# A change to a kernel

A Trainium2 kernel in raw Bass. Each change is traced through the code before it is run; then its result is given, and at the end why.

## The inputs

From the reference program:

~~~python
kernel_name = 'mk_sandwich_d1_jaxref_r4_8b3aa0'
~~~

The reference program's inputs, by name, type and shape:

~~~text
L0_attn_x: float32 [4, 1024, 256]
L0_attn_Wq: float32 [256, 256]
L0_attn_bq: float32 [256]
L0_attn_Wk: float32 [256, 256]
L0_attn_bk: float32 [256]
L0_attn_Wv: float32 [256, 256]
L0_attn_bv: float32 [256]
L0_attn_Wp: float32 [256, 256]
L0_attn_bp: float32 [256]
L0_ffn_w1_w: float32 [1024, 256]
L0_ffn_w1_s: float32 [1024]
L0_ffn_w2_w: float32 [1024, 256]
L0_ffn_w2_s: float32 [1024]
L0_ffn_h1_w: float32 [1024, 1024]
L0_ffn_h1_s: float32 [1024]
L0_ffn_h2_w: float32 [1024, 1024]
L0_ffn_h2_s: float32 [1024]
L0_ffn_w3_w: float32 [256, 1024]
L0_ffn_w3_s: float32 [256]
~~~

## The kernel

This version passes the check below. Parts that the changes do not touch are left out, as marked.

~~~python
from contextlib import ExitStack
from dataclasses import dataclass
import concourse.bass as bass
from concourse import mybir
F32 = mybir.dt.float32
F32R = mybir.dt.float32r
BF16 = mybir.dt.bfloat16
I32 = mybir.dt.int32
ACT = mybir.ActivationFunctionType
ALU = mybir.AluOpType
AX = mybir.AxisListType
P = 128
BATCH, SEQ, DIM = 4, 1024, 256
HEADS, HEAD_DIM = 16, 16
HIDDEN = 1024
# ... lines 16 to 21 left out
HT = HIDDEN // P
QUAD = 4
QUADS = BATCH * HEADS // QUAD
ST = SEQ // P
# ... lines 26 to 33 left out
QUADS_OF_BATCH = HEADS // QUAD
BATCH_BLOCKS = SEQ // BLK
HALVES = QUADS * BATCH_BLOCKS
TURNS_OF_BATCH = QUADS_OF_BATCH * BATCH_BLOCKS * ST
# ... lines 38 to 68 left out
LAYERS, HK, HM = 2, HT // 2, HIDDEN // 2
HB = BLK // 2
SUM_KINDS = ("S3", "S1", "S2", "S4")
SUM_UNITS = LAYERS * HK * len(SUM_KINDS)
STREAMED = ("S2", "S3", "S4")
SUM_TURNS = (2, 3, 4, 5, 10, 11, 12, 13, 18, 19, 20, 21, 25, 27, 29, 31, 37, 38, 41, 42, 45, 47, 48, 52, 54, 55, 56, 57, 58,
# ... lines 75 to 169 left out
def layer(nc, x, attn_w, attn_wT, attn_b, attn_b_rows, ffn_w, ffn_s, ffn_s3, out):
    dram = {}
    def scratch(name, shape, dt):
        dram[name] = nc.dram_tensor(name, shape, dt, kind="Internal").ap()
# ... lines 174 to 179 left out
    sum_scr = scratch("sum_scr", (LAYERS * len(STREAMED), P, HK * HM), F32)
    inv_scr = scratch("inv_scr", (HEADS, BLK), F32)
    with ExitStack() as keep, ExitStack() as until_ffn:
# ... lines 183 to 226 left out
            zn=sb("zn", [P, TILES, DIM], F32),
# ... lines 228 to 236 left out
        attention(nc, c, qk_scr, v_scr, m_scr, y_scr, ffn_w, w_scr, sum_scr, W, quads, first, x, tail_in, inv_scr, spent)
        until_ffn.close()
        tail_ffn(nc, x, y_scr, sum_scr, inv_scr, c, W, tail_in, out)
# ... lines 240 to 633 left out
def attention(nc, const, qk_scr, v_scr, m_scr, y_scr, ffn_w, w_scr, sum_scr, W, quads, first, x, tail_in, inv_scr, spent):
# ... lines 635 to 643 left out
    y_hi, y_lo, zn = x_hi, x_lo, tail_in.zn
    part_hi, part_lo = tail_in.y, tail_in.sums
    with ExitStack() as ctx:
# ... lines 647 to 651 left out
        UNITS_OF_BATCH = PAIRS * TURNS_OF_BATCH
        TURNS = BATCH * TURNS_OF_BATCH
# ... lines 654 to 736 left out
        proj_done = sem("at_proj_done")
        x1_steps = sem("at_x1_steps")
        sum_made = sem("sum_made")
        sum_checked = sem("sum_checked")
        sum_stored = [sem(f"sum_stored{i}") for i in range(3)]
# ... lines 742 to 745 left out
        PROJECTED = BATCH_BLOCKS * (BATCH - 1)
        LN_ALL = PROJECTED + 2
# ... lines 748 to 752 left out
        def sum_at(j):
            n = j % 6 if j < SUM_UNITS // 2 else j % 4
            if n < 2:
                return qk[n][:, :]
            if n < 4:
                return v_aug[:, :, :, :, :].rearrange("p q t j n -> p (q t j n)")[:, (n - 2) * HM:(n - 1) * HM]
            return xb[:, :, :].rearrange("p t c -> p (t c)")[:, (n - 4) * HM:(n - 3) * HM]
        def wait_sum_stores(eng, pairs):
            for r in range(3):
                n = len(range(r, pairs, 3))
                if n:
                    eng.wait_ge(sum_stored[r], 32 * n)
        def quarter_of_w(l, kt, m, k):
            at = H_AT[l] + (k * HK + kt) * HIDDEN + m * HM
            return W[:, at:at + HM].bitcast(F32)
# ... lines 768 to 771 left out
        def _(sp):
# ... lines 773 to 775 left out
                    at = hh * HALF + STACK
                    sp.dma_start(q_st[u][at:at + 2, :, :].bitcast(F32), m_scr[:, g * QUAD:(g + 1) * QUAD, :]
                                 .rearrange("s (j h) t -> h s j t", h=2)[hh]).then_inc(done, 16)
            def most_of_rows(b):
                g = b * QUADS_OF_BATCH
                if b == 0:
                    sp.wait_ge(stored, 16 * REST_STORES)
                    sp.wait_ge(first.v_stored, 16 * (BATCH_BLOCKS + 1))
                sp.wait_ge(loaded[0], loads_of(g))
                sp.wait_ge(m_loaded[0], m_loads_of(g))
                sp.wait_ge(shift_stored, 16 * (b + 1))
                with sp.Fori(0, QUADS_OF_BATCH) as i:
                    sp.wait_ge(mx_turned[b], i + 1)
                    load_stacks(sp, qk_scr, q_st[0], k_st[0], i + g, mx_loaded[b])
                    sp.wait_ge(mx_split[b], 3 * (i + 1) + 1)
                    sp.dma_start(m_rows[bass.ds(i * N + g * N, N), :, :], m_part[:, :, :].bitcast(F32))\
                        .then_inc(mx_stored[b], 16)
                sp.wait_ge(mx_stored[b], 16 * (QUADS_OF_BATCH + 1))
                load_stacks(sp, qk_scr, q_st[0], k_st[0], g, mx_loaded[b])
                load_shift(g, mx_loaded[b])
            def to_scratch(i):
                sp.dma_start(w_scr[:, i * W_CHUNK:(i + 1) * W_CHUNK],
                             ffn_w[:, i * W_CHUNK:(i + 1) * W_CHUNK]).then_inc(w_in_scr, 16)
            def load_w(i):
                sp.wait_ge(w_in_scr, 16 * (i + 1))
                sp.dma_start(W[:, i * W_CHUNK:(i + 1) * W_CHUNK].bitcast(F32),
                             w_scr[:, i * W_CHUNK:(i + 1) * W_CHUNK]).then_inc(w_loaded, 16)
                if i + 1 < QUADS:
                    to_scratch(i + 1)
            def store_y(n):
                g, tb = divmod(n, BATCH_BLOCKS)
                sp.wait_ge(y_copied, n + 1)
                sp.dma_start(y_scr[g * P:(g + 1) * P, tb * BLK:(tb + 1) * BLK], y_sb[tb][:, :])\
                    .then_inc(y_stored[tb], 16)
            def load_xb(n):
                if n:
                    sp.wait_ge(x_turned, CT * n)
                sp.dma_start(xb[:, :, :], x_blk[BATCH_BLOCKS + n]).then_inc(xb_loaded, 16)
            def store_part(b, u, n, m):
                slot = m % 2
                sp.wait_ge(lo_done, QK * n + m + 1)
                for s, src in enumerate((part_hi, part_lo)):
                    sp.dma_start(qk_rows[s, m // CT, b, m % CT, :, u * BLK:(u + 1) * BLK], src[:, slot, :])\
                        .then_inc(part_stored[slot], 16)
            def store_v(b, u, n):
                sp.wait_ge(v_biased, n + 1)
                sp.dma_start(v_rows[b, :, :, TILES * u:TILES * (u + 1), :].rearrange("q p s n -> p q (s n)"),
                             v_aug[:, :, :, :, :].rearrange("p q t j n -> p q (t j n)")).then_inc(v_stored, 16)
            def store_shift(b):
                sp.wait_ge(shift_done, b)
                sp.dma_start(m_scr[0, b * HEADS:(b + 1) * HEADS], shift[:, :].bitcast(F32)).then_inc(shift_stored, 16)
            def load_first_shift(b):
                for hh in range(2):
                    at = hh * HALF + STACK
                    sp.dma_start(q_st[0][at:at + 1, :, :].bitcast(F32),
                                 shift[hh * PAIRS:(hh + 1) * PAIRS, :].bitcast(F32)).then_inc(m_loaded[0], 16)
            def load_first_quad(b):
                for i in range(2):
                    sp.wait_ge(part_stored[i], 16 * 2 * (QK // 2) * BATCH_BLOCKS * b)
                load_stacks(sp, qk_scr, q_st[0], k_st[0], b * QUADS_OF_BATCH, loaded[0])
                for hh in range(2):
                    at = hh * HALF + STACK + 1
                    sp.dma_start(q_st[0][at:at + 1, :, :].bitcast(F32),
                                 m_scr[1:2, b * HEADS + hh * PAIRS:b * HEADS + (hh + 1) * PAIRS, :]).then_inc(m_loaded[0], 16)
            def projected(b, t):
                for u, n, at in blocks_of(b):
                    for m in range(QK):
                        if t == at.qk[m] + 1:
                            store_part(b, u, n, m)
                    if t == at.turn[1] + 1 and n + 1 < PROJECTED:
                        load_xb(n + 1)
                    if t == at.v[1] + 4:
                        store_v(b, u, n)
                    if u == BATCH_BLOCKS - 1:
                        if t == at.qk[QK - 1] + 5:
                            load_first_quad(b)
                        if t == at.v[1] + 5:
                            sp.wait_ge(v_stored, 16 * BATCH_BLOCKS * b)
                            load_v(sp, v_scr, quads, b * QUADS_OF_BATCH, 0)
                if t == AT_SPREAD + 1:
# ... lines 856 to 872 stand in the diff
                    load_few_sums(sp, y_scr, few_sums, 0, 0, few_loaded)
                    load_tail_y(sp, y_scr, tail_in, 0, 0)
                if t == 24:
                    sp.wait_ge(tail_in.inverted, 1)
                    store_inverses(sp, inv_scr, few_sums, inv_stored)
                    sp.wait_ge(inv_stored, 16)
                    spread_inverses(sp, inv_scr, tail_in)
                if t == 26:
                    sp.dma_start(tail_in.x1[:, :, :], x_blk[0]).then_inc(tail_in.x_loaded[0], 16)
            load_xb(0)
            for u in range(BATCH_BLOCKS):
                sp.dma_start(v_rows[0, :, :, TILES * u:TILES * (u + 1), :].rearrange("q p s n -> p q (s n)"),
                             first.v_aug[u][:, :, :, :, :].rearrange("p q t j n -> p q (t j n)")).then_inc(first.v_stored, 16)
            sp.dma_start(m_scr[0, 0:HEADS], shift[:, :].bitcast(F32)).then_inc(shift_stored, 16)
            for s in range(2):
                for u in range(BATCH_BLOCKS):
                    sp.dma_start(qk_pairs[s, 0, 1, :, :, u * BLK:(u + 1) * BLK],
                                 first.part[s][u][:, 2:4, :].bitcast(F32)).then_inc(stored, 16)
            for b in range(BATCH):
                if b:
                    sp.wait_ge(flag_set, b)
                wide = sp.value_load(const.wide_range[:, b:b + 1], min_val=0, max_val=1)
                with sp.If(wide):
                    most_of_rows(b)
                if b == 0:
                    sp.wait_ge(first.v_stored, 16 * (BATCH_BLOCKS + 1))
                    load_quad(sp, qk_scr, v_scr, quads, 1, 1)
                    to_scratch(0)
                    sp.wait_ge(shift_stored, 16)
                    load_shift(1, m_loaded[1])
                for t in range(TURNS_OF_BATCH):
                    turn = b * TURNS_OF_BATCH + t
                    if turn > ST and turn % ST == LAG - 1:
                        n = turn // ST - 1
                        store_y(n)
                        g = n // BATCH_BLOCKS + 2
                        if n % BATCH_BLOCKS and g < QUADS and g % QUADS_OF_BATCH:
                            load_quad(sp, qk_scr, v_scr, quads, g, g % 2)
                            sp.wait_ge(shift_stored, 16 * (g // QUADS_OF_BATCH + 1))
                            load_shift(g, m_loaded[g % 2])
                    if b + 1 < BATCH:
                        projected(b + 1, t)
                    else:
                        prepared(t)
                    if t in AT_W:
                        if turn == AT_W[0]:
                            sp.wait_ge(stored, 16 * REST_STORES)
                        load_w(len(AT_W) * b + AT_W.index(t))
            store_y(HALVES - 1)
            wait_sum_stores(sp, SUM_UNITS // 2)
        @block.gpsimd
        def _(pool):
            def ln_rstd(n):
                pool.wait_ge(var_done, TILES * (n + 1))
                pool.tensor_tensor(std[:, :], mean_var[:, :, 1], eps_row[:, :], ALU.add).then_inc(std_done, 1)
                pool.wait_ge(std_done, n + 1)
                pool.tensor_tensor(rstd[:, :], std[:, :], power[:, :], ALU.pow).then_inc(rstd_done, 1)
            def bias_v(n):
                pool.wait_ge(v_read, CT * (n + 1))
                pool.tensor_tensor(v_aug[:, :, :, :, 0:HEAD_DIM], v_aug[:, :, :, :, 0:HEAD_DIM],
                                   v_shaped(const.bias_row, TILES), ALU.add).then_inc(v_biased, 1)
# ... lines 934 to 939 stand in the diff
            for s in mx_stored:
                pool.sem_inc(s, 16)
            pool.memset(eps_row[:, :], EPS).then_inc(set_done, 1)
            pool.memset(power[:, :], -0.5).then_inc(set_done, 1)
            pool.memset(half[:, :], 0.5).then_inc(set_done, 1)
            pool.memset(ones[:, :], 1.0).then_inc(set_done, 1)
            pool.memset(v_aug[:, :, :, :, HEAD_DIM:], 1.0).then_inc(set_done, 1)
            pool.wait_ge(set_done, 5)
            for b in range(1, BATCH):
                for u in range(BATCH_BLOCKS):
                    n = BATCH_BLOCKS * (b - 1) + u
# ... lines 951 to 958 stand in the diff
                if b:
                    pe.wait_ge(probs_ready, b * UNITS_OF_BATCH)
                with pe.Fori(0, QUADS_OF_BATCH) as i:
                    pe.wait_ge(mx_loaded[b], 16 * STACK_LOADS * (i + 1))
                    for a in range(N):
                        j, t = divmod(a, ST)
                        pe.wait_ge(mx_reduced[b], i * N + max(a - 2, 0) + 1)
                        for h in range(2):
                            rows = slice((j % 2) * HALF, (j % 2) * HALF + STACK)
                            mm = pe.matmul(s_ps[a % 3][:, h, :], q_st[0][rows, j // 2, t * P:(t + 1) * P],
                                           k_st[0][rows, j // 2, h * BLK:(h + 1) * BLK], start=True, stop=True)
                        mm.then_inc(mx_scored[b], 1)
                    pe.wait_ge(mx_reduced[b], (i + 1) * N + 1)
                    pe.wait_ge(mx_split[b], 3 * i + 1)
                    pe.transpose(turned_ps, row_top[:, :], ident[:, :]).then_inc(mx_turned[b], 1)
                pe.wait_ge(mx_loaded[b], 16 * (STACK_LOADS * (QUADS_OF_BATCH + 1) + 2))
                pe.wait_ge(mx_split[b], 3 * QUADS_OF_BATCH + 1)
            def scores(turn):
                n, s = divmod(turn, ST)
                g, tb = divmod(n, BATCH_BLOCKS)
                u = g % 2
                if s == 0 and tb == 0:
                    pe.wait_ge(loaded[u], loads_of(g))
                    pe.wait_ge(m_loaded[u], m_loads_of(g))
                for pp in range(PAIRS):
                    a = PAIRS * turn + pp
                    if a >= 3:
                        pe.wait_ge(probs_ready, a - 2)
                    for hh in range(2):
                        rows = slice(hh * HALF, hh * HALF + STACK_M)
                        i = pe.matmul(s_ps[a % 3][:, hh, :], k_st[u][rows, pp, s * P:(s + 1) * P],
                                      q_st[u][rows, pp, tb * BLK:(tb + 1) * BLK], start=True, stop=True)
                    i.then_inc(scored, 1)
            def pv(turn):
                n, s = divmod(turn, ST)
                g = n // BATCH_BLOCKS
                pe.wait_ge(probs_ready, PAIRS * (turn + 1))
                if turn == 0:
                    pe.wait_ge(first.v_loaded, 16 * BATCH_BLOCKS)
                if s == 0 and n:
                    pe.wait_ge(y_copied, n)
                for j in range(QUAD):
                    i = pe.matmul(y_ps[32 * j:32 * j + VCOLS, :], v_st[g % 2][:, s, VCOLS * j:VCOLS * (j + 1)],
                                  probs[(PAIRS * turn + j // 2) % PROBS][:, j % 2, :],
                                  start=(s == 0), stop=(s == ST - 1), tile_position=(0, 32 * j))
                i.then_inc(pv_done, 1)
            def turn_x(b, u, n, c):
                pe.wait_ge(norm_done, TILES * (n + 1))
                if c:
                    pe.wait_ge(x_read, CT * n + 1)
                elif u:
                    pe.wait_ge(norms_read, n)
                elif b > 1:
                    pe.wait_ge(column_done, 2 * (b - 1))
                for t in range(TILES):
                    i = pe.transpose(p_ps[:, t * P:(t + 1) * P], xb[:, t, c * P:(c + 1) * P], ident[:, :])
                i.then_inc(x_turned, 1)
            def project_qk(n, m):
                pe.wait_ge(x_read, CT * (n + 1))
                if m:
                    pe.wait_ge(qk_read, QK * n + m)
                for c in range(CT):
                    w = signs[:, m // CT, c, (m % CT) * P:(m % CT + 1) * P]
                    pe.matmul(p_ps[:, :], w, x_hi[:, c, :], start=(c == 0), stop=False)
                    i = pe.matmul(p_ps[:, :], w, x_lo[:, c, :], start=False, stop=(c == CT - 1))
                i.then_inc(qk_done, 1)
            def project_v(n, i):
                if i:
                    pe.wait_ge(v_read, CT * n + i)
                else:
                    pe.wait_ge(qk_read, QK * (n + 1))
                for a in range(TILES // CT):
                    t = i * (TILES // CT) + a
                    for c in range(CT):
                        pe.matmul(tokens_ps[:, a, :], x_hi[:, c, t * P:(t + 1) * P], signs[:, 2, c, :],
                                  start=(c == 0), stop=False)
                        mm = pe.matmul(tokens_ps[:, a, :], x_lo[:, c, t * P:(t + 1) * P], signs[:, 2, c, :],
                                       start=False, stop=(c == CT - 1))
                mm.then_inc(v_done, 1)
            def sum_squares(n):
# ... lines 1039 to 1081 left out
            def turn_x1(c):
                pe.wait_ge(norm_done, TILES * LN_ALL)
                if c:
                    pe.wait_ge(x_read, CT * PROJECTED + 1)
# ... lines 1086 to 1088 left out
            def turn_bits():
                pe.wait_ge(bits_done, 1)
                pe.wait_ge(x_read, CT * (PROJECTED + 1))
# ... lines 1092 to 1099 left out
            for b in range(BATCH):
# ... lines 1101 to 1107 left out
                for t in range(TURNS_OF_BATCH):
                    turn = b * TURNS_OF_BATCH + t
# ... lines 1110 to 1127 left out
        def _(dve):
# ... lines 1129 to 1165 left out
            def ln_norm(n, dst, src):
                dve.wait_ge(rstd_done, n + 1)
                for t in range(TILES):
                    dve.tensor_scalar(dst[:, t, :], src[:, t, :], mean_var[:, t, 0:1], rstd[:, t:t + 1],
# ... lines 1170 to 1219 left out
                    dve.wait_ge(root_done, b - 1)
                dve.tensor_reduce(top_qk[:, :], top_ps.rearrange("a (s h) -> a s h", s=2), AX.X,
                                  ALU.max).then_inc(column_done, 1)
                dve.wait_ge(column_done, 2 * b - 1)
                dve.tensor_scalar(product[:, :], top_qk[:, 0:1], top_qk[:, 1:2], NORMS_MARGIN, ALU.mult,
                                  ALU.mult).then_inc(product_done, 1)
                dve.wait_ge(product_done, b)
                dve.tensor_scalar(const.wide_range[:, b:b + 1], product[:, :], NORMS_LIMIT, None, ALU.is_gt)\
                    .then_inc(flag_set, 1)
            def fill_shift(b):
                dve.wait_ge(bound_spread, b)
                dve.tensor_scalar(shift_col[:, :], bound_ps, -1.0, HEADROOM / SCALE, ALU.mult, ALU.add)\
                    .then_inc(column_done, 1)
                dve.wait_ge(column_done, 2 * b)
                dve.wait_ge(shift_stored, 16 * b)
                dve.tensor_copy(shift[:, :], shift_col[:, :].to_broadcast([HEADS, SEQ])).then_inc(shift_done, 1)
            def projected(b, t):
                for u, n, at in blocks_of(b):
                    if t == at.stats:
                        block_stats(n)
                    if t == at.norm:
                        ln_norm(n, xb, xb)
                    for c in range(CT):
                        if t == at.turn[c]:
                            split_x(n, c)
                        if t == at.v[c]:
                            scale_v(n, c)
                    for m in range(QK):
                        if t == at.qk[m]:
                            split_qk(n, m)
                    if t == at.sums:
                        top_norm(n)
                        if u == BATCH_BLOCKS - 1:
                            top_of_batch(b)
                if t == AT_TOP:
                    flag(b)
                if t == AT_SPREAD:
                    fill_shift(b)
                if b + 1 < BATCH:
                    if t == TURNS_OF_BATCH + EARLY:
                        block_stats(BATCH_BLOCKS * b)
                    if t == TURNS_OF_BATCH + LATE:
                        ln_norm(BATCH_BLOCKS * b, xb, xb)
            def sum_of_weights(j):
                l, kt, kind = j // 16, j % 16 // 4, SUM_KINDS[j % 4]
                a11, a12, a21, a22 = (quarter_of_w(l, kt, m, k) for m, k in ((0, 0), (0, 1), (1, 0), (1, 1)))
                dst, prior = sum_at(j), sum_at(j - 1)
                wait_sum_stores(dve, j // 2 - (2 if j < SUM_UNITS // 2 else 1))
                if j:
                    dve.wait_ge(sum_made, j)
                    dve.wait_ge(sum_checked, 2 * j)
                else:
                    dve.wait_ge(v_stored, 16 * PROJECTED)
                if kind == "S3":
                    dve.tensor_tensor(dst, a11, a21, ALU.subtract).then_inc(sum_made, 1)
                elif kind == "S1":
                    dve.tensor_tensor(dst, a21, a22, ALU.add).then_inc(sum_made, 1)
                elif kind == "S2":
                    dve.tensor_tensor(dst, prior, a11, ALU.subtract).then_inc(sum_made, 1)
                else:
                    dve.tensor_tensor(dst, a12, prior, ALU.subtract).then_inc(sum_made, 1)
                dve.wait_ge(sum_made, j + 1)
                dve.wait_ge(low_bits_done, 4 * (QUADS - len(AT_W) + sum(c < SUM_TURNS[j] for c in AT_CHECK)))
                bits = low_bits[:, 0:HM]
                dve.tensor_scalar(bits, dst.bitcast(I32), LOW_BITS, None, ALU.bitwise_and).then_inc(sum_checked, 1)
                dve.wait_ge(sum_checked, 2 * j + 1)
                dve.tensor_reduce(w_bits[:, 2 * QUADS + j:2 * QUADS + j + 1], bits, AX.X, ALU.max).then_inc(sum_checked, 1)
            def prepared(t):
                n = PROJECTED
                if t in SUM_TURNS:
                    sum_of_weights(SUM_TURNS.index(t))
                if t == 22:
                    dve.wait_ge(few_loaded, 16 * CT)
                    dve.reciprocal(few_sums, few_sums).then_inc(tail_in.inverted, 1)
                if t == 32:
                    divide_y(dve, tail_in, 0)
                if t == 33:
                    dve.wait_ge(tail_in.y_done, 1)
                    dve.tensor_copy(y_hi[:, :, :], tail_in.y[:, :, :]).then_inc(x1_steps, 1)
                if t == 34:
# ... lines 1300 to 1305 stand in the diff
                    dve.tensor_tensor(zn[:, i * per_bank:(i + 1) * per_bank, :], tokens_ps,
                                      row_by_tile(const.alpha_row[:, 1, :], per_bank), ALU.mult).then_inc(x1_steps, 1)
                if t == 39:
                    dve.wait_ge(x1_steps, Z_SCALED + 1)
                    dve.tensor_tensor(zn[:, :, :], zn[:, :, :], row_by_tile(const.bias_row[:, 1, :], TILES),
                                      ALU.add).then_inc(x1_steps, 1)
                if t == 40:
                    dve.wait_ge(x1_steps, Z_BIASED)
                    ln_stats(n, zn)
                if t == 43:
                    ln_norm(n, zn, zn)
                if t == 44:
                    dve.wait_ge(norm_done, TILES * (n + 1))
                    dve.wait_ge(tail_in.x_loaded[0], 16)
                    dve.tensor_tensor(tail_in.x1[:, :, :], tail_in.x1[:, :, :], zn[:, :, :], ALU.add)\
                        .then_inc(x1_steps, 1)
                if t == 46:
                    dve.wait_ge(x1_steps, Z_ADDED)
                    ln_stats(n + 1, tail_in.x1)
                if t == 49:
                    ln_norm(n + 1, zn, tail_in.x1)
                if t in (51, 53):
                    split_x(n, (t - 51) // 2)
                if t == 62:
                    dve.wait_ge(low_bits_done, 4 * QUADS)
                    dve.wait_ge(sum_checked, 2 * SUM_UNITS)
                    dve.tensor_reduce(row_bits[:, :], w_bits[:, :], AX.X, ALU.max).then_inc(bits_done, 1)
                if t == 63:
                    dve.wait_ge(bits_turned, 1)
                    dve.tensor_reduce(top_bits[:, :], bits_ps, AX.X, ALU.max).then_inc(bits_done, 1)
                    dve.wait_ge(bits_done, 2)
                    dve.tensor_scalar(tail_in.all_exact[:, :], top_bits[:, :], 0.0, None, ALU.is_le).then_inc(bits_done, 1)
            dve.memset(y_ps[:, :], 0.0).then_inc(y_cleared, 1)
            for b in range(BATCH):
                if b:
                    dve.wait_ge(flag_set, b)
                wide = dve.value_load(const.wide_range[:, b:b + 1], min_val=0, max_val=1)
                with dve.If(wide):
                    most_of_rows(b)
                for t in range(TURNS_OF_BATCH):
                    turn = b * TURNS_OF_BATCH + t
                    if turn > ST and turn % ST == LAG - 1:
                        copy_y(turn // ST - 1)
                    if b + 1 < BATCH:
                        projected(b + 1, t)
                    else:
                        prepared(t)
                    if t in AT_CHECK:
                        i = len(AT_W) * b + AT_CHECK.index(t)
                        if b + 1 == BATCH:
                            dve.wait_ge(sum_checked, 2 * sum(s <= t for s in SUM_TURNS))
                        check_w(2 * i)
                        check_w(2 * i + 1)
            copy_y(HALVES - 1)
            dve.wait_ge(bits_done, 3)
def tail_ffn(nc, x, y_scr, sum_scr, inv_scr, const, W, tail_in, out):
    scales, ident, eps = const.scales, const.ident, const.eps
    y, x_loaded, y_done = tail_in.y, tail_in.x_loaded, tail_in.y_done
    x_blk = x_by_block(x)
    o_blk = x_by_block(out)
    with ExitStack() as ctx:
        def sb(name, shape, dt):
            return ctx.enter_context(nc.sbuf_tensor(name, shape, dt))
        def sem(name):
            return ctx.enter_context(nc.semaphore(name))
        x1 = [tail_in.x1, sb("x1_1", [P, TILES, DIM], F32)]
        zn, x2_hi, x2_lo = tail_in.zn, tail_in.x2_hi, tail_in.x2_lo
        y_hi, y_lo = x2_hi, x2_lo
        feed = [sb(f"feed{l}", [P, 4, 2, BLK], F32) for l in range(LAYERS)]
        RING = 3
        op_hi = [sb(f"op_hi{r}", [P, 2, BLK], F32R) for r in range(RING)]
        op_lo = [sb(f"op_lo{r}", [P, 2, BLK], F32R) for r in range(RING)]
        sums = [sb(f"sums_of_w{u}", [P, HK, HM], F32R) for u in range(2)]
        gate = [sb(f"gate{a}", [P, BLK], F32) for a in range(2)]
        o_sb = sb("o_sb", [P, TILES, DIM], F32)
        few_sums = sb("few_sums", [P, FEW], F32)
        KINDS = OUT, Z, X1 = range(3)
        stats = [sb(f"ln_stats{n}", [P, TILES, 6], F32) for n in KINDS]
        mean_var = [sb(f"ln_mean_var{n}", [P, TILES, 2], F32) for n in KINDS]
        std = [sb(f"ln_std{n}", [P, TILES], F32) for n in KINDS]
        rstd = [sb(f"ln_rstd{n}", [P, TILES], F32) for n in KINDS]
# ... lines 1387 to 1391 left out
        bank = [ctx.enter_context(nc.psum_tensor(f"ffn_ps{a}", [P, BLK], F32)) for a in range(6)]
        side = ctx.enter_context(nc.psum_tensor("side_ps", [P, CT, BLK], F32))
        side_t = side[:, :, :].rearrange("p a (t c) -> p (a t) c", c=DIM)
        BANKS_X, BANKS_Y, BANKS_Z = (0, 1), (2, 3), (4, 5)
        BANK_ORDER = BANKS_X + BANKS_Z + BANKS_Y
# ... lines 1397 to 1438 left out
        PRODUCTS = ("A11 B11", "A12 B21", "S1 T1", "S2 T2", "S3 T3", "A22 T4", "S4 B22")
        NP = len(PRODUCTS)
        K_C11, K_C11_END, K_Z, K_U2, K_U3, K_C21, K_C12 = range(NP)
        PRODUCT_BANKS = (BANKS_X, BANKS_Y, BANKS_Z, BANKS_X, BANKS_X, BANKS_X, BANKS_Z)
# ... lines 1443 to 1456 left out
        def added_at(i, l, q, h):
            return 12 * i + 6 * l + 2 * ADDED.index(q) + h + 1
        def gelu_at(i, l, q, h):
            return 16 * i + 8 * l + 2 * GELUS.index(q) + h + 1
# ... lines 1461 to 1500 left out
        def _(sp):
            def stream(i, n):
# ... lines 1503 to 1507 left out
                sp.dma_start(sums[n % 2][:, :, :].rearrange("p k m -> p (k m)").bitcast(F32), sum_scr[n])\
# ... lines 1509 to 1541 left out
        def _(pe):
# ... lines 1543 to 1571 left out
            def first_tile(i, t):
                wait_first_bank(i, t)
                n, w_at = t // 2, (W1_AT, W2_AT)[t % 2]
                dst = bank[BANK_ORDER[t % 6]][:, :]
                for c in range(CT):
                    w = W[:, w_at + c * HIDDEN + n * P:w_at + c * HIDDEN + (n + 1) * P].bitcast(form)
                    pe.matmul(dst, w, x2_hi[:, c, :].bitcast(form), start=(c == 0), stop=False)
                    mm = pe.matmul(dst, w, x2_lo[:, c, :].bitcast(form), start=False, stop=(c == CT - 1))
# ... lines 1580 to 1610 left out
            def weights(l, k, kt, m):
                name = PRODUCTS[k].split()[0]
                if name in STREAMED:
                    w = sums[(3 * l + (K_U2, K_U3, K_C12).index(k)) % 2][:, kt, m * P:(m + 1) * P]
                else:
                    m_half, k_half = {"A11": (0, 0), "A12": (0, 1), "S1": (1, 0), "A22": (1, 1)}[name]
                    at = H_AT[l] + (k_half * HK + kt) * HIDDEN + m_half * HM + m * P
                    w = W[:, at:at + P]
                return w.bitcast(form)
            def product(i, l, k):
                slot, fresh = (NP * l + k) % RING, k in (K_C11, K_C11_END, K_Z)
                pe.wait_ge(op_lo_done, op_at(i, l, k))
                if k in (K_U2, K_U3, K_C12):
                    n = 3 * l + (K_U2, K_U3, K_C12).index(k)
                    pe.wait_ge(sums_loaded[n % 2], 16 * (3 * i + n // 2 + 1))
                for h in range(2):
                    wait_product_bank(i, l, k, h)
                    dst = bank[PRODUCT_BANKS[k][h]]
                    for kt in range(HK):
                        cols = slice(kt % 2 * HB, (kt % 2 + 1) * HB)
                        for a in range(2):
                            w = weights(l, k, kt, 2 * h + a)
                            for part in (op_hi, op_lo):
                                mm = pe.matmul(dst[:, a * HB:(a + 1) * HB], w, part[slot][:, kt // 2, cols].bitcast(form),
                                               start=(fresh and kt == 0 and a == 0 and part is op_hi),
                                               stop=(kt == HK - 1 and a == 1 and part is op_lo),
                                               skip_group_check=not fresh)
                    mm.then_inc(tile_done, 1)
            def out_part(i, dst, r, s, a, first, last):
# ... lines 1640 to 1643 left out
                for part in (op_hi, op_lo):
                    mm = pe.matmul(dst, part[o % RING][:, s // 2, tokens].bitcast(form), w,
                                   start=(first and part is op_hi), stop=(last and part is op_lo))
                return mm
            def out_tiles(i, j):
                pe.wait_ge(added, added_at(i, 1, Q11, j))
                dst = bank[BANKS_Y[j]]
                for r in (2 * j, 2 * j + 1):
                    pe.wait_ge(op_lo_done, OPS * i + LAYERS * NP + r + 1)
                    for s in range(HK):
                        for a in range(2):
                            mm = out_part(i, dst[:, a * DIM:(a + 1) * DIM], r, s, a,
# ... lines 1656 to 1700 left out
        def _(act):
# ... lines 1702 to 1749 left out
            def gelu(i, l, q, h):
                dst = feed[1 - l][:, q, h, :]
# ... lines 1752 to 1754 left out
                else:
                    act.wait_ge(added, added_at(i, l, q, h))
                    src = dst
                for a in range(2):
                    at = (SH1_AT, SH2_AT)[l] + HK * (q // 2) + 2 * h + a
                    cols = slice(a * HB, (a + 1) * HB)
                    g = act.activation(dst[:, cols], src[:, cols], ACT.Gelu, scale=scales[:, at:at + 1])
                g.then_inc(gelu_done, 1)
            def normalise(n, count, dst, src, done):
                act.wait_ge(ln_shift_done[n], count)
                for a in range(TILES):
                    act.activation(dst[:, a, :], src[:, a, :], ACT.Identity, bias=shift[n][:, a:a + 1],
# ... lines 1767 to 1839 left out
        def _(dve):
# ... lines 1841 to 1848 left out
            def prod(i, n):
# ... lines 1850 to 1854 left out
                dst = feed[0][:, 2 * half:2 * half + 2, n % HK // 2, n % 2 * HB:(n % 2 + 1) * HB]
                dve.scalar_tensor_tensor(dst, bank[BANK_ORDER[(2 * n + 1) % 6]][:, :].rearrange("p (j t) -> p j t", j=2),
# ... lines 1857 to 1886 left out
            def add_c11(i, l, h):
                dst = feed[1 - l][:, Q11, h, :]
                dve.wait_ge(copied, copied_at(i, l, 0, h))
                dve.wait_ge(tile_done, tile_at(i, l, K_C11_END, h))
                dve.tensor_tensor(dst, bank[BANKS_Y[h]][:, :], dst, ALU.add).then_inc(added, 1)
            def add_c22(i, l, h):
                dst = feed[1 - l][:, Q22, h, :]
                dve.wait_ge(copied, copied_at(i, l, 1, h))
                dve.wait_ge(tile_done, tile_at(i, l, K_U3, h))
                dve.tensor_tensor(dst, bank[BANKS_X[h]][:, :], dst, ALU.add).then_inc(added, 1)
            def add_c12(i, l, h):
                dst = feed[1 - l][:, Q12, h, :]
                dve.wait_ge(copied, copied_at(i, l, 2, h))
                dve.wait_ge(tile_done, tile_at(i, l, K_C12, h))
                dve.tensor_tensor(dst, bank[BANKS_Z[h]][:, :], dst, ALU.add).then_inc(added, 1)
# ... lines 1902 to 2042 left out
def kernel(L0_attn_x, L0_attn_Wq, L0_attn_bq, L0_attn_Wk, L0_attn_bk, L0_attn_Wv, L0_attn_bv, L0_attn_Wp,
# ... lines 2044 to 2066 left out
    ins = {name: nc.dram_tensor(name, a.shape, mybir.dt.from_np(a.dtype), kind="ExternalInput").ap()
           for name, a in arrays.items()}
    out = nc.dram_tensor("out", (BATCH, SEQ, DIM), F32, kind="ExternalOutput").ap()
# ... lines 2070 to 2072 left out
~~~

## The check

Each version is built for the chip and then run in the instruction-level simulator with its race detector on. The run must end, and the outputs must be finite and agree with the reference within bounds. A version can fail by a data race, a semaphore race, a deadlock, NaN or inf, wrong values, a read of memory that it has not written, or a refusal by the build. The simulator fills memory that was never written with NaN and refuses most reads of bytes that still belong to an earlier tile.

## Change 1, to the kernel above

~~~diff
--- before.py
+++ after.py
@@ -856,17 +856,7 @@
                     sp.wait_ge(shift_done, b)
                     load_first_shift(b)
                     store_shift(b)
-            def store_sum(j):
-                l, kt, kind = j // 16, j % 16 // 4, SUM_KINDS[j % 4]
-                if kind == "S1":
-                    dst = quarter_of_w(l, kt, 1, 0)
-                else:
-                    dst = sum_scr[len(STREAMED) * l + STREAMED.index(kind), :, kt * HM:(kt + 1) * HM]
-                sp.wait_ge(sum_made, j + 1)
-                sp.dma_start(dst, sum_at(j)).then_inc(sum_stored[j // 2 % 3], 16)
             def prepared(t):
-                if t in SUM_TURNS:
-                    store_sum(SUM_TURNS.index(t))
                 if t == 11:
                     for i in range(2):
                         sp.wait_ge(part_stored[i], 16 * 2 * (QK // 2) * PROJECTED)
@@ -934,6 +924,14 @@
             def root(b):
                 pool.wait_ge(product_done, b)
                 pool.tensor_tensor(bound[:, :], product[:, :], half[:, :], ALU.pow).then_inc(root_done, 1)
+            def store_sum(j):
+                l, kt, kind = j // 16, j % 16 // 4, SUM_KINDS[j % 4]
+                if kind == "S1":
+                    dst = quarter_of_w(l, kt, 1, 0)
+                else:
+                    dst = sum_scr[len(STREAMED) * l + STREAMED.index(kind), :, kt * HM:(kt + 1) * HM]
+                pool.wait_ge(sum_made, j + 1)
+                pool.dma_start(dst, sum_at(j)).then_inc(sum_stored[j // 2 % 3], 16)
             pool.sem_clear(spent)
             for s in mx_turned + mx_split + mx_reduced:
                 pool.sem_inc(s, 1)
@@ -951,8 +949,13 @@
                     ln_rstd(n)
                     bias_v(n)
                 root(b)
-            ln_rstd(PROJECTED)
-            ln_rstd(PROJECTED + 1)
+            for t in range(TURNS_OF_BATCH):
+                if t in SUM_TURNS:
+                    store_sum(SUM_TURNS.index(t))
+                if t == 40:
+                    ln_rstd(PROJECTED)
+                if t == 46:
+                    ln_rstd(PROJECTED + 1)
         @block.tensor
         def _(pe):
             def most_of_rows(b):
@@ -1300,6 +1303,8 @@
                     dve.wait_ge(x1_steps, Y_HI)
                     dve.tensor_tensor(y_lo[:, :, :], tail_in.y[:, :, :], y_hi[:, :, :].bitcast(F32),
                                       ALU.subtract).then_inc(x1_steps, 1)
+                if t == 36:
+                    wait_sum_stores(dve, 6)
                 if t in (36, 38):
                     i, per_bank = (t - 36) // 2, TILES // CT
                     dve.wait_ge(proj_done, i + 1)
~~~

### Trace

**Step 1, the hunks in order.**
- H1: `store_sum` and its call in `prepared(t)` leave the SP stream. Touched: `sum_at(j)` slots (qk, v_aug, xb), `W` quarters, `sum_scr`, `sum_made`, `sum_stored`.
- H2: the same `store_sum` appears on gpsimd, with `pool.wait_ge` and `pool.dma_start`.
- H3: the two trailing `ln_rstd` calls become a 64-turn loop: stores at `SUM_TURNS`, `ln_rstd(PROJECTED)` at t 40, `ln_rstd(PROJECTED + 1)` at t 46.
- H4: DVE gains `wait_sum_stores(dve, 6)` at t 36, before the first `zn` write.

**Step 2, removed waits on SP (H1).** The only wait that left SP is `sum_made >= j + 1`. Could SP now run ahead harmfully? At t 11 it waits `part_stored[i]` up to the last projected part before `load_tail_y` overwrites `tail_in.y`, which is `part_hi`. `store_y` still holds SP at `y_copied` once every 8 turns. At t 24 SP waits `tail_in.inverted`, given by DVE at t 22, then `inv_stored`. The t 26 load of `tail_in.x1` used to follow `sum_made >= 13`; its bytes must survive as x1 past t 49. None of the printed slots (qk, v_aug) can be those bytes, since they take sums after t 37. The definitions of `few_sums` and x1 are left out, so aliasing there cannot be read.

**Step 3, the operands on the new engine (H2).** `sum_at` and `quarter_of_w` are both in SBUF, `sum_scr` is DRAM, and none is PSUM. The S1 target is bitcast to F32. The Trainium skill's DMA page puts casts on GpSimd only, so SWDGE has no dtype restriction that the SP version escaped. Each DMA is 128 rows of 512 × 4 = 2048 bytes, a small descriptor count. The names `quarter_of_w` and `sum_at` are in `attention`'s scope before the blocks.

**Step 4, deadlock through pool's order (H3).** Printed `SUM_TURNS` begins 2, 3, 4, 5 (j 0–3), 10–13 (4–7), 18–21 (8–11), 25, 27, 29, 31 (12–15), 37, 38 (16, 17), 41, 42 (18, 19), 45, 47, 48, 52 (20–23).
- First trip: t 2, pool waits `sum_made >= 1`. DVE gives it at t 2 after `v_stored >= 16 * PROJECTED`. That needs the six stored v blocks, whose `bias_v` pool finished in the earlier loop. `root(3)` waits `product_done >= 3`, given by `flag(3)` at AT_TOP, as before.
- Middle: at t 40 pool has issued j 0–17 and waits `var_done`, given by `ln_stats(n, zn)` on DVE at t 40. Before t 40 DVE needs j 17's wait: 17 // 2 − 1 = 7 pairs, j up to 13, issued already. DVE at t 41 (j 18) needs 8 pairs, j up to 15, issued. DVE at t 43 needs `rstd_done` from t 40.
- At t 45 (j 20) DVE needs 9 pairs, up to j 17. Pool meets j 20's `sum_made >= 21` from that DVE turn, then `ln_rstd(PROJECTED + 1)` with DVE's t 46 stats; DVE's `ln_norm` at t 49 follows. At t 48 (j 22) DVE needs 10 pairs, up to j 19, issued at t 42.
- In general DVE at j waits for stores of pairs below j // 2 − 1 or j // 2 − 2, all earlier in pool's order. Pool's order matches DVE's turn order, so no cycle forms. Neither 40 nor 46 is in the list.

**Step 5, slot reuse.** Does a sum overwrite a slot whose store still reads? j 6 reuses slot 0 of j 0 (pair 0): 6 // 2 − 2 = 1 pair waited. j 12 reuses j 6 (pair 3): 4 pairs, 0–3. j 15 reuses j 9 (pair 4): 5 pairs. At the change of modulus, j 16 takes slot 0, last used by j 12 (pair 6): 7 pairs, 0–6. j 18 takes slot 2 of j 14 (pair 7): 8 pairs. j 20 takes slot 0 of j 16 (pair 8): 9 pairs. Every reuse waits on a completion semaphore, so the queue does not matter.

**Step 6, semaphore counts.** The DMA page warns that DMAs sharing a semaphore can fill each other's count. Pair p and p + 3 share `sum_stored[p % 3]`. Pair p + 3's first store needs `sum_made >= 2p + 7`, and DVE makes j = 2p + 6 only after p + 1 pairs in the first half (one more in the second), so pair p has landed in full. Within a pair only the full 32 is waited for. No mixture can pass early.

**Step 7, the added wait (H4).** What does it guard? Slots 4 and 5 are in `xb`, used by j 4, 5, 10, 11; after j 15 the modulus drops to 4 and `xb` is no longer used. `xb`'s definition is left out, and the timing fits `zn` sharing its bytes. If so, the stores of pair 5 must land before t 36 writes `zn`. j 15 proves only pairs 0–4, which leaves pair 5 open. `wait_sum_stores(dve, 6)` asks for `sum_stored[r] >= 64` for each r: pairs 0 and 3, 1 and 4, 2 and 5. Pair 8, which shares r = 2, cannot start until DVE makes j 16 at t 37. So 64 on r = 2 means pair 5 exactly. For r 0 and 1, pairs 6 and 7 may be in flight, but pairs 3 and 4 were already waited for. The stores up to j 11 are issued by pool at t 21, with nothing in front that needs t 36. The wait stands before both `zn` writes.

**Step 8, W quarter of S1.** The store into `a21` waits `sum_made >= j + 1`. DVE's reads of a21 are by S3 (j − 1) and S1 (j), both finished by then; S2 and S4 read a11, a12 and `prior`. The body of `check_w` is left out; its ordering with the store ran through `sum_made`, and that wait is unchanged on pool.

**Step 9, the end.** Is every store complete before the tail reads? `wait_sum_stores(sp, SUM_UNITS // 2)` stays: 16 pairs, r 0 asks 192, r 1 and 2 ask 160. SP itself later loads `sum_scr[n]`, so that read follows in SP's own order. The PE's read of S1 from W lies in the later block; the barrier is not printed, but SP held the same wait before that block.

**Step 10, neighbours on pool.** `ln_rstd` rewrites `std` only after `var_done`, and reads it after `std_done >= n + 1`; interleaved DMAs touch neither. Contention for the shared port with DVE causes delay only.

**Step 11, weighing.** No fault was found. The riskiest access is the `zn` write at t 36 against pool's stores from `xb`; `wait_sum_stores(dve, 6)` closes it. What remains is unseen aliasing on the SP loads that now run slightly less tightly paced. The forecast is that the check passes.

Verdict before the run: it passes the check (chance of passing: 86 in 100).

### Result

The version passed the check. It also gave the right result on a Trainium2 chip.

## Why change 1 passed

A near version failed with a data race:

~~~text
RaceCondition: Single-core race (core 0)
WRITE(zn) without proper synchronization with prior op READ(zn) that updates sum_stored2 to 48, but this WRITE only waited on sum_stored2 >= 32. The prior op is SDMA packets on SWDGE queue 0 (qPoolDynamic) engines 0,1,2,3,4,5,6,7,8,9,10,11,12,13,14,15 (#10 on engine 0).
Prior Instruction I-1417 :  PL DMACopy wait:S[sum_made]>=11 out=[dt.float32@sum_scr_set+1024:[[2048, 128], [1, 512]]] in=[dt.float32@zn_set:[[1024, 128], [1, 512]]] queue=qPoolDynamic mode=Copy oob_is_err=True cce_op=AluOpType.bypass single_packet=False ant_dge_precooked=False  update:S[sum_stored2]+=16
[cut]
~~~

From that version to this one:

~~~diff
--- before.py
+++ after.py
@@ -1304,4 +1304,6 @@
                     dve.tensor_tensor(y_lo[:, :, :], tail_in.y[:, :, :], y_hi[:, :, :].bitcast(F32),
                                       ALU.subtract).then_inc(x1_steps, 1)
+                if t == 36:
+                    wait_sum_stores(dve, 6)
                 if t in (36, 38):
                     i, per_bank = (t - 36) // 2, TILES // CT
~~~

The place most likely to break was the first write of `zn` at turn 36. Sums 4, 5, 10 and 11 take slots 4 and 5 of `sum_at`, the bytes of `xb`, which the message names `zn`. Their stores now run on the Pool queue.

Before turn 36 the strongest store wait is sum 15's `wait_sum_stores(dve, j // 2 - (2 if j < SUM_UNITS // 2 else 1))`: 5 pairs, so 64, 64 and 32 on the three semaphores. Pair 5, sums 10 and 11, is not covered.

The near version lacked `wait_sum_stores(dve, 6)`, and the message reports this gap: a store of `zn` gated by `sum_made` at 11 (sum 10) that raises `sum_stored2` to 48, against a write that waited for 32. The added line asks for 64 on each semaphore. Pair 8, the next user of that semaphore, starts only at turn 37, so 64 means that pair 5 has landed. The deciding rule, a full completion count before overwriting a DMA's source, is in the message and the Trainium skill.

In the passing kernel the stores stood on SP, ahead of later SP loads that DVE waits for. The skill says a later descriptor's completion on one engine's queue shows earlier ones have finished reading. That this protected `zn` there is likely; bodies are left out.

The trace in hindsight. The forecast was right. Step 7 decided it: sum 15 proves pairs 0 to 4 only, and six pairs mean 64 on each semaphore. The near version's 48 and 32 agree with those counts.



Step 7 guessed that `xb` shares bytes with `zn`, its definition being left out; the message's read of `zn` by the store gated at `sum_made` 11 confirms it. Steps 2, 8 and 9 leaned on left-out lines: aliasing of `few_sums` and `tail_in.x1`, the body of `check_w`, and the barrier before the tail. The check's pass shows no race there in the simulator, and the right result on a chip found no visible harm.

To carry over. When DMA stores move to another engine's queue, list every later overwrite of their source bytes, aliased names included, and check that the last store of each slot, not only those before the next slot reuse, is covered by a full completion count.
